# A change to a kernel

A Trainium2 kernel in Tile. Each change is traced through the code before it is run; then its result is given, and at the end why.

## The inputs

From the reference program:

~~~python
kernel_name = 'mk_decoder_postln_d1_seqx_r4_4fc5f6'
~~~

The reference program's inputs, by name, type and shape:

~~~text
x: float32 [2, 512, 1024]
ctx_4096: float32 [2, 1024, 1024]
L0_attn_wq: float32 [4096, 1024]
L0_attn_wk: float32 [1024, 1024]
L0_attn_wv: float32 [1024, 1024]
L0_attn_wo: float32 [1024, 4096]
L0_xattn_x1_scale: float32 [1]
L0_xattn_x1_zp: float32 [1]
L0_xattn_x2_scale: float32 [1]
L0_xattn_x2_zp: float32 [1]
L0_ffn_w_gate: float32 [2752, 1024]
L0_ffn_w_up: float32 [2752, 1024]
L0_ffn_w_down: float32 [1024, 2752]
~~~

## The kernel

This version passes the check below. Parts that the changes do not touch are left out, as marked.

~~~python
from contextlib import ExitStack
import concourse.bass as bass
import concourse.tile as tile
from concourse import mybir
from concourse.bass import ts
from concourse.masks import make_identity
from concourse._compat import with_exitstack
F32 = mybir.dt.float32
BF16 = mybir.dt.bfloat16
I32 = mybir.dt.int32
F32R = mybir.dt.float32r
AF = mybir.ActivationFunctionType
ALU = mybir.AluOpType
AX = mybir.AxisListType
PSUM = bass.MemoryType.PSUM
P = 128
B = 2
N = 512
NT = B * N
D = 1024
KC = D // P
NTT = NT // P
TPB = N // P
NQ = 32
NKV = 8
G = NQ // NKV
M = 1024
INTER = 2752
NCHUNK = INTER // P
REST = INTER - NCHUNK * P
HALF = 512
BLOCK = P // G
KH = KC // 2
NH = N // 2
Q4 = D // 4
LN_EPS = 1e-5
QSCALE = P ** -0.5
# ... lines 38 to 43 stand in the diff
    r0 = pool.tile([P, 1], F32, tag="ln_r0", name="ln_r0")
    nc.vector.reciprocal(r0, sd)
    c = pool.tile([P, 1], F32, tag="ln_c", name="ln_c")
    nc.vector.scalar_tensor_tensor(c, r0, r0, ve, ALU.mult, ALU.mult)
    nc.vector.tensor_scalar(c, c, -0.5, 1.5, ALU.mult, ALU.add)
    r = pool.tile([P, 1], F32, tag="ln_r", name="ln_r")
    nc.vector.tensor_tensor(r, r0, c, ALU.mult)
    return r
def layer_norm(nc, pool, x):
    stats = pool.tile([P, 2, 6], F32, tag="ln_stats", name="ln_stats")
    for h in range(2):
        nc.vector.bn_stats(stats[:, h, :], x[:, ts(h, HALF)])
# ... lines 56 to 60 left out
    nc.vector.tensor_scalar(x, x, mv[:, 0:1], r, ALU.subtract, ALU.mult)
def strassen_right(nc, pool, x, name):
    b11, b12, b21, b22 = (x[:, ts(k, KH), ts(n, NH)] for k in range(2) for n in range(2))
    t = pool.tile([P, 4, KH, NH], F32, tag="t", name=name)
    t1, t2, t3, t4 = (t[:, k] for k in range(4))
# ... lines 66 to 70 left out
def strassen_left(nc, tc, pool, w, name):
    a11, a12, a21, a22 = (w[:, h, ts(k, KH)] for h in range(2) for k in range(2))
    s = pool.tile([P, 3, KH, P], F32, tag="s", name=name)
    s1, s2, s4 = (s[:, k] for k in range(3))
# ... lines 75 to 79 left out
def strassen(nc, spaces, work, left, right, outs, name):
    c11, c12, c21, c22 = outs
    def like(y):
        return y if len(c11.shape) == 2 else y.rearrange("p (k c) -> p k c", c=c11.shape[2])
    def product(ps, k, start):
        for c in range(KH):
            nc.tensor.matmul(ps, left[k - 1][:, c, :], right[k - 1][:, c, :],
                             start=start and c == 0, stop=c == KH - 1, skip_group_check=True)
    def bank(k):
        return spaces[k // 2].tile([P, NH], F32, tag="p", name=f"prod{k}_{name}")
    p1, u2, u3 = (work.tile([P, NH], F32, tag=f"st{k}", name=f"st{k}_{name}", bufs=1) for k in range(3))
    one, two = bank(0), bank(1)
    product(one, 1, True)
    nc.scalar.copy(p1, one)
    yield
    product(two, 6, True)
    nc.vector.tensor_tensor(u2, two, p1, ALU.add)
    yield
    roomy = spaces[0] is not spaces[1]
    if roomy:
        three = bank(2)
        product(three, 5, True)
        yield
    product(one, 2, False)
    nc.scalar.copy(c11, like(one))
    yield
    product(two, 7, False)
    nc.vector.tensor_tensor(u3, two, p1, ALU.add)
    yield
    if roomy:
        nc.vector.tensor_tensor(c22, like(three), like(u3), ALU.add)
        four = bank(3)
        product(four, 4, True)
        nc.vector.tensor_tensor(c21, like(four), like(u3), ALU.add)
        yield
    else:
        three = bank(2)
        product(three, 5, True)
        nc.vector.tensor_tensor(c22, like(three), like(u3), ALU.add)
        yield
        product(two, 4, False)
        nc.vector.tensor_tensor(c21, like(two), like(p1), ALU.add)
        yield
    product(three, 3, False)
    nc.vector.tensor_tensor(c12, like(three), like(u2), ALU.add)
    yield
class Background:
    def __init__(self):
        self.queue = []
    def add(self, steps, share=1):
        self.queue.append([steps, share, 0])
    def step(self):
        while self.queue:
            item = self.queue[0]
# ... lines 134 to 136 left out
            try:
                next(item[0])
                return
            except StopIteration:
                self.queue.pop(0)
    def drain(self):
        while self.queue:
            for _ in self.queue.pop(0)[0]:
                pass
def attention(nc, tc, consts, xbuf, tpool, wpool, ps_p, ps_y, dram, kept, complete, between):
    ident, mask_i, keep_cur = consts
    xT_d, wq_d, wk_d, wv_d = dram
    with ExitStack() as ctx:
        qpool = ctx.enter_context(tc.tile_pool(name="a_q", bufs=2))
        kvpool = ctx.enter_context(tc.tile_pool(name="a_kv", bufs=2))
# ... lines 152 to 158 stand in the diff
        order = [(b, g, j) for b, g in groups for j in range(PAIRS)]
        weights, lefts, right = {}, {}, {}
        def load_weight(n):
            if n >= len(order):
                return
            _, g, j = order[n]
            w = wpool.tile([P, 2, KC, P], F32, tag="w", name=f"w_{n}")
            for h in range(2):
                src = (wv_d if h else wk_d)[g] if j == 0 else wq_d[g * G + 2 * (j - 1) + h]
                nc.sync.dma_start(out=w[:, h], in_=src)
            weights[n] = w
        def prepare(n):
            if n < len(order):
                lefts[n] = strassen_left(nc, tc, wpool, weights[n], f"s_{n}")
        def load_x(b):
            xT = xbuf.tile([P, KC, N], F32, tag=f"x{b}", name=f"xT{b}")
            for c in range(KC):
                if b == 0 and c in (0, 1, 3, 5):
                    these = slice(c, c + (1 if c == 0 else 3 if c == 5 else 2))
                    for h, src in enumerate((wk_d, wv_d)):
                        nc.sync.dma_start(out=weights[0][:, h, these], in_=src[0][:, these])
                queue = nc.scalar if b == 0 else nc.sync
# ... lines 181 to 183 left out
        weights[0] = wpool.tile([P, 2, KC, P], F32, tag="w", name="w_0")
        x0 = load_x(0)
        load_weight(1)
        qT, kT, vT, v, vd = {}, {}, {}, {}, {}
# ... lines 188 to 201 left out
        def project(n):
            b, g, j = order[n]
            if j == 0:
                c1 = kT[b, g] = kvpool.tile([P, N], F32, tag="kT", name=f"kT_{n}")
                c2 = vT[b, g] = kvpool.tile([P, N], F32, tag="vT", name=f"vT_{n}", bufs=1)
            else:
                if j == 1:
                    qT[b, g] = qpool.tile([P, N // BLOCK, G, BLOCK], F32, tag="qT", name=f"qT_{b}_{g}")
# ... lines 210 to 214 left out
            outs = [c[:, ts(half, c.shape[1] // 2)] for c in (c1, c2) for half in range(2)]
            for k, _ in enumerate(strassen(nc, (ps_p, ps_y if b == 0 else ps_p), work, lefts.pop(n), right[b], outs, n)):
                if k == 4:
                    prepare(n + 1)
                elif k == 6:
                    load_weight(n + 2)
                yield
        def transpose_v(b, g):
            ps = ps_t.tile([P, TPB, P], F32, tag="t", name=f"vtr_{b}_{g}")
            for i in range(TPB):
                nc.tensor.transpose(ps[:, i, :], vT[b, g][:, ts(i, P)], ident)
            v[b, g] = kvpool.tile([P, TPB, P], F32, tag="v", name=f"v_{b}_{g}")
            nc.scalar.copy(v[b, g], ps)
            vd[b, g] = kvpool.tile([P, TPB - 1, P], F32, tag="vd", name=f"vd_{b}_{g}")
            nc.vector.tensor_tensor(vd[b, g], v[b, g][:, 1:], v[b, g][:, : TPB - 1], ALU.subtract)
        def pieces(m):
            b, g = groups[m]
            for j in range(PAIRS):
                yield from project(m * PAIRS + j)
# ... lines 234 to 263 stand in the diff
            total = work.tile([P, G], F32, tag="total", name=f"total_{b}_{g}_{i}")
            for h in range(G):
                nc.scalar.activation(
                    s[:, h, :], s[:, h, :], AF.Exp, bias=top[:, h : h + 1], scale=QSCALE,
                    accum_out=total[:, h : h + 1],
                )
            inv = work.tile([P, G], F32, tag="inv", name=f"inv_{b}_{g}_{i}")
            nc.vector.reciprocal(inv, total)
            nc.vector.tensor_tensor(s, s, inv.unsqueeze(2).to_broadcast([P, G, P]), ALU.mult)
            return s
        def transpose_p(b, g, i, s):
            ps = ps_t.tile([P, G, P], F32, tag="t", name=f"pt_{b}_{g}_{i}")
            for c in range(G):
                nc.tensor.transpose(ps[:, :, ts(c, BLOCK)], s[:, c, :], ident)
            cur = work.tile([P, G, P], F32, tag="cur", name=f"cur_{b}_{g}_{i}", bufs=1)
            if i == 0:
                nc.vector.tensor_copy(cur, ps)
                return cur, None
            both = work.tile([P, G, P], F32, tag="both", name=f"both_{b}_{g}_{i}", bufs=1)
# ... lines 283 to 289 stand in the diff
                return
# ... lines 291 to 324 stand in the diff
        for m, (b, g) in enumerate(groups):
            if m + 1 == NKV:
                x1 = load_x(1)
# ... lines 328 to 359 stand in the diff
        load(n)
    yield
    x = respool.tile([P, TPB, D], F32, tag="xres", name=f"xres{b}")
# ... lines 363 to 412 stand in the diff
        self.ident, self.ident_bf, self.ones_bf = consts
        self.sc_d = sc_d
        self.a2, self.base = {}, {}
    def constants(self):
        nc, sc_d, one = self.nc, self.sc_d, self.pools[0]
        self.par = par = one.tile([P, 4], F32, tag="par", name="par")
        for k in range(4):
            nc.sync.dma_start(out=par[:, k : k + 1], in_=sc_d[k].partition_broadcast(P))
        self.inv = inv = one.tile([P, 4], F32, tag="inv", name="inv")
        self.tc.keep_in_program_order(nc.vector.reciprocal(inv[:, 0:1], par[:, 0:1]))
        nc.vector.reciprocal(inv[:, 2:3], par[:, 2:3])
        self.s12 = one.tile([P, 1], F32, tag="s12", name="s12")
        nc.vector.tensor_tensor(self.s12, par[:, 0:1], par[:, 2:3], ALU.mult)
        self.c12 = c12 = one.tile([P, 2], F32, tag="c12", name="c12")
        for k in range(2):
            nc.vector.tensor_scalar(c12[:, k : k + 1], par[:, 2 * k + 1 : 2 * k + 2], -1.0, QMID, ALU.mult, ALU.add)
        self.kcc = one.tile([P, 1], F32, tag="kcc", name="kcc")
        nc.vector.scalar_tensor_tensor(self.kcc, c12[:, 0:1], float(M), c12[:, 1:2], ALU.mult, ALU.mult)
        self.down = one.tile([P, 1], F32, tag="down", name="down")
        self.tc.keep_in_program_order(nc.vector.memset(self.down, -(RND + QMID)))
# ... lines 433 to 441 left out
    def whole(self, out, tmp, total=None):
        return self.nc.scalar.activation(out, tmp, AF.Identity, bias=self.down, accum_out=total)
    def context(self, b):
        nc = self.nc
        one, raw, work, ps_p = self.pools
# ... lines 447 to 449 left out
        for c in range(KC):
            r = raw.tile([P, D], F32, tag="raw", name=f"raw_{b}_{c}")
            nc.sync.dma_start(out=r, in_=self.ctx_d[b, ts(c, P), :])
            a = one.tile([P, D], BF16, tag=f"a2_{c}", name=f"a2_{b}_{c}")
            self.quantise(r, 1, r)
            yield
            self.tc.keep_in_program_order(self.whole(a, r))
            a2.append(a)
            yield
        base = self.base[b] = one.tile([P, D], F32, tag="base", name=f"base_{b}")
        for e in range(2):
            pairs = raw.tile([P, KC // 2, HALF], BF16, tag="raw", name=f"pairs_{b}_{e}")
            for c in range(KC // 2):
                first, second = (a2[2 * c + k][:, ts(e, HALF)] for k in range(2))
                add = nc.vector.tensor_tensor(pairs[:, c], first, second, ALU.add)
                if c == 0:
                    self.tc.keep_in_program_order(add)
            ps = ps_p.tile([P, HALF], F32, tag="p", name=f"cs_{b}_{e}")
            for c in range(KC // 2):
                nc.tensor.matmul(ps, self.ones_bf, pairs[:, c], start=c == 0, stop=c == KC // 2 - 1)
            nc.vector.tensor_scalar(base[:, ts(e, HALF)], ps, self.c12[:, 0:1], self.kcc, ALU.mult, ALU.add)
        yield
# ... lines 472 to 479 stand in the diff
            layer_norm(nc, work, x)
            tmp = raw.tile([P, D], F32, tag="raw", name=f"tmp_{t}")
            a1 = work.tile([P, D], BF16, tag="a1", name=f"a1_{t}", bufs=1)
            rows = work.tile([P, 1], F32, tag="rows", name=f"rows_{t}")
            self.quantise(x, 0, tmp)
            self.whole(a1, tmp, rows)
            nc.vector.tensor_tensor(rows, rows, self.c12[:, 1:2], ALU.mult)
            yield
            a1T = work.tile([P, KC, P], BF16, tag="a1T", name=f"a1T_{t}", bufs=1)
            ps = ps_p.tile([P, KC, P], BF16, tag="p", name=f"q_{t}")
            for c in range(KC):
                nc.tensor.transpose(ps[:, c, :], a1[:, ts(c, P)], self.ident_bf)
            nc.scalar.copy(a1T, ps)
            yield
            for e in range(2):
                half = ts(e, HALF)
                ps = ps_p.tile([P, HALF], F32, tag="p", name=f"m_{t}_{e}")
                for c in range(KC):
                    nc.tensor.matmul(ps, a1T[:, c, :], a2[c][:, half], start=c == 0, stop=c == KC - 1)
# ... lines 499 to 501 left out
            yield
            for e in range(2):
                ps = ps_p.tile([P, KC // 2, P], F32, tag="p", name=f"x2_{t}_{e}")
                for c in range(KC // 2):
                    nc.tensor.transpose(ps[:, c, :], x[:, ts(e * (KC // 2) + c, P)], self.ident)
                nc.scalar.copy(x2T[:, ts(e, KC // 2), ts(i, P)], ps)
            if t in self.spill:
                nc.sync.dma_start(out=self.spill[t], in_=x)
            yield
def load_factors(nc, pool, gate_up, m, name):
    wgu_d, rest_d, sums = gate_up
    w = pool.tile([P, 4, KH, P], F32, tag="w", name=f"wgu_{name}")
    if m == NCHUNK:
        rest = w[:, 0:2].rearrange("p a c i -> p (a c) i")
        nc.sync.dma_start(out=rest, in_=rest_d)
        return rest
    s = pool.tile([P, 3, KH, P], F32, tag="s", name=f"sgu_{name}")
    nc.sync.dma_start(out=w[:, 0:2], in_=wgu_d[m, :, 0].rearrange("p (j c) i -> p j c i", j=2))
    nc.sync.dma_start(out=s, in_=sums[m][:, 0:3])
# ... lines 521 to 535 stand in the diff
        units = [(b, m) for b in range(B) for m in range(PER)]
        held_from = len(units) - HELD
        acc, raw, halves, acts = {}, {}, {}, {}
        def load_unit(u):
            if u < len(units) and u not in left:
                left[u] = load_factors(nc, wpool, gate_up, units[u][1], u)
        def load_down(u):
            m = units[u][1]
            w = raw[u] = wdp.tile([P, D], F32, tag="wd", name=f"wd_{u}", bufs=1)
            rows = P if m < NCHUNK else REST
            if rows < P:
                nc.gpsimd.memset(w[rows:], 0.0)
            nc.sync.dma_start(out=w[:rows], in_=wd_d[m * P : m * P + rows, :])
        def split(u):
            slot = (u - PER) % 8 if u >= PER else 0
            if slot in (3, 4):
                if slot == 3:
                    room_x.append(xbuf.tile([P, 4, D], F32R, tag="x0", name=f"halves_{u}"))
                hi, lo = (room_x[-1][:, 2 * (slot - 3) + k] for k in range(2))
            else:
                places = [(wdp, "hi"), (wdp, "lo")]
# ... lines 557 to 563 stand in the diff
            nc.vector.tensor_tensor(lo, raw[u], hi.bitcast(F32), ALU.subtract)
            halves[u] = (hi, lo)
        def activate(u, g, up):
            if u < PER:
                act = acts[u] = inter.tile([P, N], F32R, tag="act", name=f"act_{u}")
            else:
                act = acts[u] = one_pool.tile([P, N], F32R, tag=f"a2_{(u - PER) % 8}", name=f"act_{u}")
            a = work.tile([P, N], F32, tag="a", name=f"sg_{u}")
# ... lines 572 to 575 left out
            a = work.tile([P, N], F32, tag="a", name=f"mag_{u}")
            r = work.tile([P, N], F32, tag="r", name=f"rnd_{u}", bufs=1)
            nc.scalar.activation(a, g, AF.Abs)
            nc.scalar.activation(g, g, AF.Sign)
            nc.vector.tensor_scalar(r, a, RND, RND, ALU.add, ALU.subtract)
            nc.vector.tensor_tensor(a, r, a, ALU.is_gt)
            nc.vector.tensor_tensor(r, r, a, ALU.subtract)
            nc.vector.tensor_tensor(act, r, g, ALU.mult)
        def gate_up_tiles(u):
            return [work.tile([P, N], F32, tag=tag, name=f"{tag}_{u}") for tag in ("g", "u")]
        def rest_unit(u, b):
# ... lines 587 to 593 stand in the diff
            nc.scalar.copy(up[:REST], ps[REST:])
            activate(u, g, up)
        def down_parts(ps, us, i, e, start, stop):
            parts = [(acts[v], half) for v in us for half in halves[v]]
            for k, (act, half) in enumerate(parts):
                nc.tensor.matmul(ps, act[:, ts(i, P)], half[:, ts(e, HALF)],
                                 start=start and k == 0, stop=stop and k == len(parts) - 1)
        def down(us, i, e):
            b, m = units[us[0]]
            t = b * TPB + i
            ps = ps_d.tile([P, HALF], F32, tag="d", name=f"d_{us[0]}_{i}_{e}")
            down_parts(ps, us, i, e, True, True)
            if m == 0:
                if e == 0:
                    acc[t] = accp.tile([P, D], F32, tag=f"acc{i}", name=f"acc{t}")
                nc.vector.tensor_copy(acc[t][:, ts(e, HALF)], ps)
            else:
                nc.vector.tensor_tensor(acc[t][:, ts(e, HALF)], ps, acc[t][:, ts(e, HALF)], ALU.add)
            if us[-1] % PER == NCHUNK and e == 1:
                x = stream.tile([P, 2, HALF], F32, tag="right", name=f"fin_x_{t}").rearrange("p a b -> p (a b)")
                nc.sync.dma_start(out=x, in_=spill[t])
                ends.append((t, x))
        def whole_numbers(r, m, a, sign, sums):
            for k, y in enumerate(sums):
                part = ts(k, y.shape[-1])
# ... lines 619 to 624 left out
        def finish(t, x, sums=None):
            if sums is None:
                sums = [acc[t]]
                a = wdp.tile([P, D], F32, tag="wd", name=f"fin_{t}", bufs=1)
                rm = raw_pool.tile([P, 2, D], BF16, tag="raw", name=f"fin_r_{t}")
# ... lines 630 to 648 left out
        def room(t):
            w = wpool.tile([P, 2 * D], F32, tag="w", name=f"fin_{t}")
            rm = w[:, D:].bitcast(BF16).rearrange("p (k d) -> p k d", k=2)
            return w[:, :D], rm, wpool.tile([P, D], BF16, tag="s", name=f"fin_s_{t}")
        def finish_last(t, x, sums):
            a, rm, sign = room(t)
            stats = work.tile([P, 2, 6], F32, tag="stats", name="stats", bufs=1)
            for k, y in enumerate(sums):
                part = ts(k, HALF)
# ... lines 658 to 663 left out
            ve = work.tile([P, 1], F32, tag="ve", name=f"ve_{t}")
            nc.vector.tensor_scalar(ve, mv[:, 1:2], LN_EPS, None, ALU.add)
            rs = inverse_root(nc, work, ve)
            shift = work.tile([P, 1], F32, tag="shift", name=f"shift_{t}")
            nc.vector.scalar_tensor_tensor(shift, mv[:, 0:1], -1.0, rs, ALU.mult, ALU.mult)
            one, two = x[:, :HALF], x[:, HALF:]
            nc.scalar.activation(one, one, AF.Identity, bias=shift, scale=rs)
            nc.vector.tensor_scalar(two, two, mv[:, 0:1], rs, ALU.subtract, ALU.mult)
            nc.scalar.dma_start(out=out[ts(t, P), :HALF], in_=one)
            nc.sync.dma_start(out=out[ts(t, P), HALF:], in_=two)
        todo, since, ends, room_x = [], [], [], []
        for u, (b, m) in enumerate(units):
            load_down(u)
            load_unit(u + 1)
            if m == NCHUNK:
                if b == 0:
                    finish_between()
                    right[1] = strassen_right(nc, tpool, x2T[1], "t2_1")
                rest_unit(u, b)
# ... lines 683 to 689 stand in the diff
                        todo = []
                    between(k)
                    if k in (2, 5) and ends:
                        norm(*finish(*ends.pop(0)))
                activate(u, g, up)
            split(u)
            since.append(u)
            if u < held_from and (len(since) == (4 if b else 2) or u + 1 == held_from):
                assert not todo
                todo = [(since, i, e) for i in range(TPB) for e in range(2)]
# ... lines 700 to 703 left out
        for i in range(TPB):
            t, ps = TPB + i, []
            for e in range(2):
                pool, tag = (ps_d, "d") if i % 2 == 0 else (ps_p, "p")
                ps.append(pool.tile([P, HALF], F32, tag=tag, name=f"d_last_{i}_{e}"))
                nc.tensor.matmul(ps[e], ident, acc[t][:, ts(e, HALF)], start=True, stop=False)
# ... lines 710 to 715 left out
            if i < TPB - 1:
                ended.append(finish(t, xres[t], ps))
            if i:
                norm(*ended.pop(0))
        finish_last(t, xres[t], ps)
@with_exitstack
# ... lines 722 to 749 stand in the diff
    tpool = ctx.enter_context(tc.tile_pool(name="tpool", bufs=1))
    scratch = ctx.enter_context(tc.tile_pool(name="scratch", bufs=1, space=bass.MemoryType.DRAM))
    pools = (
        ctx.enter_context(tc.tile_pool(name="b_one", bufs=1)),
        ctx.enter_context(tc.tile_pool(name="b_raw", bufs=1)),
        ctx.enter_context(tc.tile_pool(name="b_work", bufs=2)),
# ... lines 756 to 786 stand in the diff
            nc.vector.tensor_tensor(b12, b22, b12, ALU.subtract)
# ... lines 788 to 810 stand in the diff
            nc.vector.tensor_tensor(a21, a11, a21, ALU.subtract)
# ... lines 812 to 833 stand in the diff
        for u in range(2):
            if u not in left:
# ... lines 836 to 852 stand in the diff
        behind.drain()
# ... lines 854 to 860 stand in the diff
    from concourse.bass_utils import run_bass_kernel_spmd
    a = {k: np.asarray(v) for k, v in inputs.items()}
    x = a["x"].reshape(NT, D)
    def heads(w, n):
        return w.reshape(n, P, KC, P).transpose(0, 3, 2, 1)
    gu = np.stack([a["L0_ffn_w_gate"], a["L0_ffn_w_up"]]).reshape(2, INTER, KC, P)
    wgu = gu[:, : NCHUNK * P].reshape(2, NCHUNK, P, KC, P).transpose(1, 4, 0, 3, 2)
    wgu_rest = gu[:, NCHUNK * P :].reshape(2 * REST, KC, P).transpose(2, 1, 0)
    wd = a["L0_ffn_w_down"].T
    arrays = {
        "x": x,
        "xT": x.T,
        "ctx": a["ctx_4096"],
        "wq": heads(a["L0_attn_wq"], NQ),
        "wk": heads(a["L0_attn_wk"], NKV),
        "wv": heads(a["L0_attn_wv"], NKV),
        "wo": a["L0_attn_wo"].T.reshape(NKV, 2, 2, P, 2, HALF).transpose(1, 4, 3, 0, 2, 5).reshape(4, P, NKV, 2, HALF),
        "s1": a["L0_xattn_x1_scale"],
# ... lines 879 to 896 left out
~~~

## The check

Each version is built for the chip and then run in the instruction-level simulator with its race detector on. The run must end, and the outputs must be finite and agree with the reference within bounds. A version can fail by a data race, a semaphore race, a deadlock, NaN or inf, wrong values, a read of memory that it has not written, or a refusal by the build. The simulator fills memory that was never written with NaN and refuses most reads of bytes that still belong to an earlier tile. Tile gives a tile its slot at its first write; tiles of one tag take their slots in the order in which the code first writes them, while other ready work may be reordered; a deadlock over slots is found when the kernel is built.

## Change 1, to the kernel above

~~~diff
--- before.py
+++ after.py
@@ -38,6 +38,8 @@
 RND = 8388608.0
 QMID = 128.0
 MASKED = -3.0e38
+HQ = HALF // 2
+SLOT = {1: 0, 2: 1, 3: 6, 4: 3, 5: 4, 6: 5, 7: 2}
 def inverse_root(nc, pool, ve):
     sd = pool.tile([P, 1], F32, tag="ln_sd", name="ln_sd")
     nc.scalar.activation(sd, ve, AF.Sqrt)
@@ -152,7 +154,7 @@
         work = ctx.enter_context(tc.tile_pool(name="a_work", bufs=2))
         ps_s = ctx.enter_context(tc.tile_pool(name="ps_s", bufs=1, space=PSUM))
         ps_t = ctx.enter_context(tc.tile_pool(name="ps_t", bufs=1, space=PSUM))
-        ps_o = ctx.enter_context(tc.tile_pool(name="ps_o", bufs=1, space=PSUM))
+        factors = ctx.enter_context(tc.tile_pool(name="a_factors", bufs=1)).tile([P, 7, 7, P], F32, tag="factors", name="factors")
         groups = [(b, g) for b in range(B) for g in range(NKV)]
         STEPS = 6
         PAIRS = 1 + G // 2
@@ -234,30 +236,33 @@
                 if j == 0:
                     transpose_v(b, g)
                     yield
-        def scores(b, g, i):
+        def scores(b, g, i, meanwhile):
             s = work.tile([P, G, P], F32, tag="s", name=f"s_{b}_{g}_{i}")
-            ps = ps_s.tile([P, G, 2 * P // BLOCK, BLOCK], F32, tag="s", name=f"ps_{b}_{g}_{i}")
-            for c in range(G):
-                at = i * P + c * BLOCK
-                cut = max(P - at, 0)
-                nc.tensor.matmul(
-                    ps[:, c, cut // BLOCK : G + 1].rearrange("p d w -> p (d w)"),
-                    qT[b, g][:, G * i + c].rearrange("p h w -> p (h w)"),
-                    kT[b, g][:, at - P + cut : at + BLOCK], start=True, stop=True,
-                )
-            blocks = s.rearrange("p c (k w) -> p (c k) w", w=BLOCK)
-            mixed = blocks[:, 0:16:5]
             if i == 0:
                 nc.gpsimd.memset(s, MASKED)
-            else:
-                nc.scalar.copy(mixed, ps[:, :, 0])
-            for d in range(1, G):
-                if i:
-                    nc.scalar.copy(blocks[:, d:16:5][:, : G - d], ps[:, : G - d, d])
-                nc.scalar.copy(blocks[:, 16 - 4 * d : 16 : 5][:, :d], ps[:, G - d :, d])
-            nc.vector.copy_predicated(
-                mixed, mask_i.unsqueeze(1).to_broadcast([P, G, BLOCK]), ps[:, :, G]
-            )
+            for pair in range(G // 2):
+                ps = ps_s.tile([P, 2, 2 * P // BLOCK, BLOCK], F32, tag="s", name=f"ps_{b}_{g}_{i}_{pair}")
+                for k in range(2):
+                    c = 2 * pair + k
+                    at = i * P + c * BLOCK
+                    cut = max(P - at, 0)
+                    nc.tensor.matmul(
+                        ps[:, k, cut // BLOCK : G + 1].rearrange("p d w -> p (d w)"),
+                        qT[b, g][:, G * i + c].rearrange("p h w -> p (h w)"),
+                        kT[b, g][:, at - P + cut : at + BLOCK], start=True, stop=True,
+                    )
+                for k in range(2):
+                    c = 2 * pair + k
+                    if i:
+                        nc.scalar.copy(s[:, c, c * BLOCK :], ps[:, k, : G - c].rearrange("p d w -> p (d w)"))
+                    if c:
+                        nc.scalar.copy(s[:, c, : c * BLOCK], ps[:, k, G - c : G].rearrange("p d w -> p (d w)"))
+                mixed = s.rearrange("p c (k w) -> p (c k) w", w=BLOCK)[:, 10 * pair : 10 * pair + 6 : 5]
+                nc.vector.copy_predicated(
+                    mixed, mask_i.unsqueeze(1).to_broadcast([P, 2, BLOCK]), ps[:, :, G]
+                )
+                if pair == 0:
+                    meanwhile()
             top = work.tile([P, G], F32, tag="top", name=f"top_{b}_{g}_{i}")
             nc.vector.tensor_reduce(top, s, AX.X, ALU.max)
             nc.vector.tensor_scalar(top, top, -QSCALE, None, ALU.mult)
@@ -283,7 +288,6 @@
             nc.vector.tensor_tensor(cur, ps, keep_cur.unsqueeze(1).to_broadcast([P, G, P]), ALU.mult)
             nc.scalar.copy(both, ps)
             return cur, both
-        outputs = {}
         def weigh(pending, meanwhile):
             if pending is None:
                 meanwhile()
@@ -291,34 +295,31 @@
             b, g, i, s = pending
             cur, both = transpose_p(b, g, i, s)
             meanwhile()
-            ps = ps_o.tile([P, G, P], F32, tag="o", name=f"o_{b}_{g}_{i}")
+            ps = ps_t.tile([P, G, P], F32, tag="t", name=f"o_{b}_{g}_{i}")
             if i == 0:
                 nc.tensor.matmul(ps, v[b, g][:, 0, :], cur, start=True, stop=True)
             else:
                 nc.tensor.matmul(ps, v[b, g][:, i - 1, :], both, start=True, stop=False)
                 nc.tensor.matmul(ps, vd[b, g][:, i - 1, :], cur, start=False, stop=True)
             half, place = divmod(i, 2)
-            if place == 0:
-                outputs[b, g, half] = work.tile([P, 2, 2, NH], F32, tag=f"oT{half}", name=f"oT_{b}_{g}_{half}", bufs=2 - half)
-            nc.scalar.copy(outputs[b, g, half][:, :, :, ts(place, P)], ps.rearrange("p (k j) t -> p k j t", k=2))
-            if i == TPB - 1:
-                keep(b, g)
-                if g == NKV - 1:
-                    complete.add(b)
-        def keep(b, g):
-            a11, a12, a21, a22 = (outputs[b, g, h][:, k] for h in range(2) for k in range(2))
-            t = work.tile([P, 3, 2, NH], F32, tag="oS", name=f"oS_{b}_{g}", bufs=1)
-            s4, s1, s2 = (t[:, k] for k in range(3))
-            nc.vector.tensor_tensor(s1, a21, a22, ALU.add)
+            nc.scalar.copy(factors[:, 2 * half : 2 * half + 2, 2 * place : 2 * place + 2],
+                           ps.rearrange("p (k j) t -> p k j t", k=2))
+            if place:
+                keep(b, g, half)
+            if i == TPB - 1 and g == NKV - 1:
+                complete.add(b)
+        def left_sums(a11, a12, a21, a22, s1, s2, s4):
+            tc.keep_in_program_order(nc.vector.tensor_tensor(s1, a21, a22, ALU.add))
             nc.vector.tensor_tensor(s2, s1, a11, ALU.subtract)
             nc.vector.tensor_tensor(a21, a11, a21, ALU.subtract)
             nc.vector.tensor_tensor(s4, a12, s2, ALU.subtract)
-            to = kept[b]
-            nc.sync.dma_start(out=to[:, 0:2, g], in_=outputs[b, g, 0])
-            nc.sync.dma_start(out=to[:, 3, g], in_=a22)
-            nc.sync.dma_start(out=to[:, 4:6, g], in_=t[:, 1:3])
-            nc.sync.dma_start(out=to[:, 6, g], in_=a21)
-            nc.sync.dma_start(out=to[:, 2, g], in_=s4)
+        def keep(b, g, half):
+            own = slice(2 * half, 2 * half + 2)
+            left_sums(*(factors[:, own, k] for k in range(7)))
+            if half:
+                left_sums(*(factors[:, k] for k in range(7)))
+            for k in (3, 4, 5, 2, 6) if half else (0, 1):
+                nc.sync.dma_start(out=kept[b][:, g, k], in_=factors[:, k])
         for _ in pieces(0):
             pass
         pending = None
@@ -328,32 +329,50 @@
                 right[1] = strassen_right(nc, tpool, x1, "t_1")
             rest = pieces(m + 1) if m + 1 < len(groups) else iter(())
             for i in range(TPB):
-                s = scores(b, g, i)
-                weigh(pending, lambda: next(rest, None) or between(b, g, i))
-                pending = b, g, i, s
-                for _ in range(STEPS - 1):
+                def other():
                     next(rest, None)
                     between(b, g, i)
+                s = scores(b, g, i, other)
+                weigh(pending, other)
+                pending = b, g, i, s
+                for _ in range(STEPS - 2):
+                    other()
             for _ in rest:
                 pass
         weigh(pending, lambda: between(B - 1, NKV - 1, TPB))
-def project_out(nc, b, xres, spaces, psum, kept, complete, wo_d, sums, x_d):
+def project_out(nc, tc, b, xres, spaces, psum, kept, complete, wo_d, sums, x_d, gap):
     respool, stream, work = spaces
     LAST = NKV - 1
-    steps = [(q, k, s) for q in range(2) for k in (1, 6, 2, 7, 5, 4, 3) for s in range(LAST + 1)]
-    steps[: 2 * NKV] = [(0, k, s) for k in (1, 6) for s in range(LAST)] + [(0, k, LAST) for k in (1, 6)]
-    AHEAD = 3
-    loaded = {}
+    grow = {1: (True, ((0, 1), (1, 0), (1, 1))), 2: (False, ((0, 0),)), 6: (True, ((0, 1),)),
+            7: (False, ((1, 1),)), 4: (False, ((1, 0),)), 5: (True, ((1, 1),)), 3: (False, ((0, 1),))}
+    steps = [(k, g) for k in grow for g in range(NKV)]
+    AHEAD = 2
+    loaded, rights = {}, {}
     def load(n):
         if n >= len(steps):
             return
-        q, k, s = steps[n]
-        left = stream.tile([P, 2, P], F32, tag="left", name=f"ol_{b}_{n}")
-        nc.sync.dma_start(out=left, in_=kept[:, k - 1, s, :, ts(q, P)])
-        right = stream.tile([P, 2, HALF], F32, tag="right", name=f"or_{b}_{n}")
+        k, g = steps[n]
+        left = stream.tile([P, 7, P], F32, tag="left", name=f"ol_{b}_{n}")
+        nc.sync.dma_start(out=left, in_=kept[:, g, SLOT[k]])
+        right = stream.tile([P, 2, 2, HQ], F32, tag="right", name=f"or_{b}_{n}")
         src = wo_d[(0, 2, 3)[k - 1]] if k <= 3 else sums[:, k - 4]
-        nc.sync.dma_start(out=right, in_=src[:, s])
+        nc.sync.dma_start(out=right.rearrange("p j e c -> p j (e c)"), in_=src[:, g])
         loaded[n] = left, right
+    def right_sums(n):
+        if n >= len(steps):
+            yield
+            return
+        right = loaded[n][1]
+        b11, b12, b21, b22 = (right[:, j, e] for j in range(2) for e in range(2))
+        t = stream.tile([P, 3, HQ], F32, tag="sums", name=f"ot_{b}_{n}", bufs=2)
+        t1, t2, t4 = (t[:, j] for j in range(3))
+        tc.keep_in_program_order(nc.vector.tensor_tensor(t1, b12, b11, ALU.subtract))
+        nc.vector.tensor_tensor(t2, b22, t1, ALU.subtract)
+        yield
+        tc.keep_in_program_order(nc.vector.tensor_tensor(b12, b22, b12, ALU.subtract))
+        nc.vector.tensor_tensor(t4, b21, t2, ALU.subtract)
+        rights[n] = dict(zip(range(1, 8), (b11, b21, b22, t4, t1, t2, b12)))
+        yield
     while b and (b - 1, "tokens") not in complete:
         yield
     for n in range(AHEAD):
@@ -363,50 +382,56 @@
     for i in range(TPB):
         nc.sync.dma_start(out=x[:, i], in_=x_d[ts(b * TPB + i, P), :])
         xres[b * TPB + i] = x[:, i]
-    for n, (q, k, s) in enumerate(steps):
-        while n + AHEAD < len(steps) and steps[n + AHEAD][2] == LAST and b not in complete:
+    for _ in right_sums(0):
+        yield
+    banks = [psum.tile([P, 2, HQ], F32, tag="p", name=f"y{k}_{b}") for k in range(4)]
+    places = {1: (0, 0), 6: (0, 1), 7: (1, 0), 2: (2, 0), 3: (2, 1), 4: (3, 0), 5: (3, 1)}
+    order = list(places)
+    def read(k):
+        w = work.tile([P, 4, HQ], F32, tag="y", name=f"yw_{b}_{k}")
+        p1, u4, u2, u3 = (w[:, j] for j in range(4))
+        q1, q6, q7, q5 = banks[0][:, 0], banks[0][:, 1], banks[1][:, 0], banks[3][:, 1]
+        add = lambda out, in0, in1: nc.vector.tensor_tensor(out, in0, in1, ALU.add)
+        nc.scalar.copy(p1, q1)
+        tc.keep_in_program_order(add(u2, q6, p1))
+        add(u3, q7, u2)
+        add(u4, q5, u2)
+        rows = w[:, 0:2], u3.unsqueeze(1).to_broadcast([P, 2, HQ])
+        grown = banks[2], banks[3]
+        to = [[x[:, 2 * h + q, ts(e, HALF)].rearrange("p (e c) -> p e c", e=2) for q in range(2)] for h, e in grow[k][1]]
+        if len(to) == 1:
+            for q in range(2):
+                add(to[0][q], grown[q], to[0][q])
+            for q in range(2):
+                add(to[0][q], rows[q], to[0][q])
+        else:
+            whole = w[:, 0:2], w[:, 2:4]
+            for q in range(2):
+                add(whole[q], grown[q], rows[q])
+            for block in to:
+                for q in range(2):
+                    add(block[q], whole[q], block[q])
+    for n, (k, g) in enumerate(steps):
+        while n + AHEAD < len(steps) and steps[n + AHEAD][1] == LAST and b not in complete:
             yield
         load(n + AHEAD)
-        left, right = loaded.pop(n)
-        if s == 0:
-            if k in (1, 6, 5):
-                ps = psum.tile([P, HALF], F32, tag="p", name=f"y_{b}_{n}")
-                if k == 1:
-                    one = ps
-                    p1, u2, u3 = (work.tile([P, HALF], F32, tag=f"y{j}", name=f"y{j}_{b}_{n}") for j in range(3))
-                elif k == 6:
-                    two = ps
-                else:
-                    three = ps
-        ps = one if k in (1, 2) else three if k in (5, 3) else two
-        for c in range(2):
-            nc.tensor.matmul(
-                ps, left[:, c], right[:, c],
-                start=k in (1, 6, 5) and s == 0 and c == 0, stop=s == LAST and c == 1,
-                skip_group_check=True,
-            )
-        if s == LAST:
-            c11, c12, c21, c22 = (x[:, 2 * h + q, ts(e, HALF)] for h in range(2) for e in range(2))
-            add = lambda out, in0, in1: nc.vector.tensor_tensor(out, in0, in1, ALU.add)
-            if k == 1:
-                nc.scalar.copy(p1, one)
-            elif k == 6:
-                add(u2, two, p1)
-            elif k == 2:
-                add(c11, one, c11)
-            elif k == 7:
-                add(u3, two, p1)
-            elif k == 5:
-                add(u3, three, u3)
-                add(c22, u3, c22)
-            elif k == 4:
-                add(p1, two, p1)
-                add(c21, p1, c21)
-            else:
-                add(u2, three, u2)
-                add(c12, u2, c12)
-                complete.add((b, q))
-        yield
+        left, mine = loaded.pop(n)[0], rights.pop(n)
+        following = right_sums(n + 1)
+        for part in (order[:4], order[4:]):
+            for j in part:
+                bank, half = places[j]
+                nc.tensor.matmul(
+                    banks[bank][:, half], left[:, SLOT[j]], mine[j],
+                    start=grow[k][0] and g == 0 and half == 0, stop=g == LAST, skip_group_check=True,
+                )
+            next(following, None)
+            if g == LAST and part[-1] == order[-1]:
+                read(k)
+                if k in (5, 3):
+                    complete.add((b, 1 if k == 5 else 0))
+                for _ in range(gap):
+                    yield
+            yield
 class Cross:
     def __init__(self, tc, consts, pools, xres, ctx_d, sc_d, spill):
         self.tc, self.nc, self.pools, self.xres, self.ctx_d, self.spill = tc, tc.nc, pools, xres, ctx_d, spill
@@ -472,8 +497,8 @@
     def tokens(self, b, x2T, complete):
         nc, a2, base = self.nc, self.a2[b], self.base[b]
         one, raw, work, ps_p = self.pools
-        for i in (0, 2, 1, 3):
-            while (b, i % 2) not in complete:
+        for i in (2, 3, 0, 1):
+            while (b, i // 2) not in complete:
                 yield
             t = b * TPB + i
             x = self.xres[t]
@@ -521,15 +546,13 @@
     nc.sync.dma_start(out=w[:, 2], in_=wgu_d[m, :, 1, KH:])
     nc.sync.dma_start(out=w[:, 3], in_=sums[m][:, 3])
     return w[:, 0], w[:, 1], s[:, 2], w[:, 2], s[:, 0], s[:, 1], w[:, 3]
-def feed_forward(nc, tc, ident, xres, spill, x2T, xbuf, tpool, wpool, left, right, gate_up, wd_d, pools, stream, out, between, finish_between):
+def feed_forward(nc, tc, ident, xres, spill, x2T, xbuf, tpool, wpool, left, right, gate_up, wd_d, pools, stream, y_work, ps_y, out, between, finish_between):
     one_pool, raw_pool, b_work, ps_p = pools
     with ExitStack() as ctx:
         accp = ctx.enter_context(tc.tile_pool(name="c_acc", bufs=1))
         work = ctx.enter_context(tc.tile_pool(name="c_work", bufs=2))
-        inter = ctx.enter_context(tc.tile_pool(name="c_inter", bufs=5))
+        inter = ctx.enter_context(tc.tile_pool(name="c_inter", bufs=3))
         wdp = ctx.enter_context(tc.tile_pool(name="c_wd", bufs=3))
-        ps_gu = ctx.enter_context(tc.tile_pool(name="ps_gu", bufs=2, space=PSUM))
-        ps_hu = ctx.enter_context(tc.tile_pool(name="ps_hu", bufs=2, space=PSUM))
         ps_d = ctx.enter_context(tc.tile_pool(name="ps_d", bufs=2, space=PSUM))
         PER = NCHUNK + 1
         HELD = 8
@@ -557,7 +580,7 @@
                 if slot == 5:
                     places = [(one_pool, "base"), (raw_pool, "raw")]
                 elif slot > 5:
-                    places = [(stream, "right")] * 2
+                    places = [(stream, "right"), (stream, "right") if slot == 6 else (y_work, "y")]
                 hi, lo = (pool.tile([P, D], F32R, tag=tag, name=f"{name}_{u}")
                           for name, (pool, tag) in zip(("hi", "lo"), places))
             nc.scalar.copy(hi, raw[u])
@@ -587,7 +610,7 @@
             g, up = gate_up_tiles(u)
             nc.gpsimd.memset(g[REST:], 0.0)
             nc.gpsimd.memset(up[REST:], 0.0)
-            ps = ps_gu.tile([P, N], F32, tag="p", name=f"rest_{u}")
+            ps = ps_p.tile([P, N], F32, tag="p", name=f"rest_{u}")
             for c in range(KC):
                 nc.tensor.matmul(ps, left[u][:, c], x2T[b][:, c], start=c == 0, stop=c == KC - 1)
             nc.scalar.copy(g[:REST], ps[:REST])
@@ -683,7 +706,7 @@
             else:
                 g, up = gate_up_tiles(u)
                 outs = g[:, :NH], g[:, NH:], up[:, :NH], up[:, NH:]
-                for k, _ in enumerate(strassen(nc, (ps_gu, ps_hu), work, left.pop(u), right[b], outs, u)):
+                for k, _ in enumerate(strassen(nc, (ps_p, ps_y if b else ps_p), work, left.pop(u), right[b], outs, u)):
                     if k == (0 if m == 0 else 3):
                         for args in todo:
                             down(*args)
@@ -722,28 +745,29 @@
 def decoder_layer(ctx, tc, x, xT, ctx_kv, wq, wk, wv, wo, s1, z1, s2, z2, wgu, wgu_rest, wd, out):
     nc = tc.nc
     const = ctx.enter_context(tc.tile_pool(name="const", bufs=1))
-    resid = ctx.enter_context(tc.tile_pool(name="resid", bufs=1))
-    stream = ctx.enter_context(tc.tile_pool(name="stream", bufs=4))
-    y_work = ctx.enter_context(tc.tile_pool(name="y_work", bufs=1))
     ident = const.tile([P, P], F32, tag="ident", name="ident")
     make_identity(nc, ident)
     ident_bf = const.tile([P, P], BF16, tag="ident_bf", name="ident_bf")
     nc.vector.tensor_copy(ident_bf, ident)
     ones_bf = const.tile([P, P], BF16, tag="ones_bf", name="ones_bf")
     nc.gpsimd.memset(ones_bf, 1.0)
-    ones = const.tile([P, P], F32, tag="ones", name="ones")
-    nc.gpsimd.memset(ones, 1.0)
-    mask = const.tile([P, P], F32, tag="mask", name="mask")
-    nc.gpsimd.affine_select(
-        out=mask, in_=ones, compare_op=ALU.is_ge, fill=0.0, base=0, pattern=[[-1, P]], channel_multiplier=1
-    )
     mask_i = const.tile([P, BLOCK], I32, tag="mask_i", name="mask_i")
-    for h in range(G):
-        nc.vector.tensor_copy(mask_i[ts(h, BLOCK)], mask[ts(h, BLOCK), ts(h, BLOCK)])
     keep_cur = const.tile([P, P], F32, tag="keep_cur", name="keep_cur")
-    nc.gpsimd.affine_select(
-        out=keep_cur, in_=ones, compare_op=ALU.is_ge, fill=0.0, base=0, pattern=[[1, P]], channel_multiplier=-1
-    )
+    with tc.tile_pool(name="masks", bufs=1) as masks:
+        ones = masks.tile([P, P], F32, tag="ones", name="ones")
+        nc.gpsimd.memset(ones, 1.0)
+        mask = masks.tile([P, P], F32, tag="mask", name="mask")
+        nc.gpsimd.affine_select(
+            out=mask, in_=ones, compare_op=ALU.is_ge, fill=0.0, base=0, pattern=[[-1, P]], channel_multiplier=1
+        )
+        for h in range(G):
+            nc.vector.tensor_copy(mask_i[ts(h, BLOCK)], mask[ts(h, BLOCK), ts(h, BLOCK)])
+        nc.gpsimd.affine_select(
+            out=keep_cur, in_=ones, compare_op=ALU.is_ge, fill=0.0, base=0, pattern=[[1, P]], channel_multiplier=-1
+        )
+    resid = ctx.enter_context(tc.tile_pool(name="resid", bufs=1))
+    stream = ctx.enter_context(tc.tile_pool(name="stream", bufs=3))
+    y_work = ctx.enter_context(tc.tile_pool(name="y_work", bufs=1))
     xres = {}
     xbuf = ctx.enter_context(tc.tile_pool(name="xbuf", bufs=1))
     wpool = ctx.enter_context(tc.tile_pool(name="weights", bufs=2))
@@ -756,31 +780,32 @@
         ctx.enter_context(tc.tile_pool(name="ps_p", bufs=2, space=PSUM)),
     )
     spill = {t: scratch.tile([P, D], F32, tag=f"spill{t}", name=f"spill{t}") for t in range(TPB)}
-    kept = [scratch.tile([P, 7, NKV, 2, NH], F32, tag=f"kept{b}", name=f"kept{b}") for b in range(B)]
+    kept = [scratch.tile([P, NKV, 7, 7, P], F32, tag=f"kept{b}", name=f"kept{b}") for b in range(B)]
+    ps_y = ctx.enter_context(tc.tile_pool(name="ps_y", bufs=4, space=PSUM))
     cross = Cross(tc, (ident, ident_bf, ones_bf), pools, xres, ctx_kv, (s1, z1, s2, z2), spill)
     behind, aside, ahead = Background(), Background(), Background()
     x2T, sums, complete = {}, [], set()
     gate_up = wgu, wgu_rest, sums
     wo_sums = scratch.tile([P, 4, NKV, 2, HALF], F32, tag="wo_sums", name="wo_sums")
-    def output(b, psum):
-        return project_out(nc, b, xres, (resid, stream, y_work), psum, kept[b], complete, wo, wo_sums, x)
+    def output(b):
+        return project_out(nc, tc, b, xres, (resid, stream, y_work), ps_y, kept[b], complete, wo, wo_sums, x, 2 if b else 4)
     def cross_tokens(b):
+        while ahead.queue:
+            yield
         x2T[b] = xbuf.tile([P, KC, N], F32, tag=f"x{b}", name=f"x2T{b}")
         yield from cross.tokens(b, x2T[b], complete)
         complete.add((b, "tokens"))
-    def sum_output_weights(pool):
+    def weights_room(in_first):
+        return (stream, "right") if in_first else (pools[1], "raw")
+    def sum_output_weights():
         steps = [(g, j, q) for g in range(NKV) for j in range(2) for q in range(2)]
-        def load(g, j, q):
-            w = pool.tile([P, 4, Q4], F32, tag="w", name=f"wo_{g}_{j}_{q}")
+        for n, (g, j, q) in enumerate(steps):
+            pool, tag = weights_room(in_first[0])
+            w = pool.tile([P, 4, Q4], F32, tag=tag, name=f"wo_{g}_{j}_{q}")
             nc.sync.dma_start(out=w, in_=wo[:, :, g, j, ts(q, Q4)].rearrange("k p e -> p k e"))
-            return w
-        ahead = load(*steps[0])
-        for n, (g, j, q) in enumerate(steps):
-            w = ahead
-            if n + 1 < len(steps):
-                ahead = load(*steps[n + 1])
+            yield
             b11, b12, b21, b22 = (w[:, k] for k in range(4))
-            t = pool.tile([P, 3, Q4], F32, tag="s", name=f"wo_sum_{g}_{j}_{q}")
+            t = stream.tile([P, 3, Q4], F32, tag="sums", name=f"wo_sum_{g}_{j}_{q}", bufs=2)
             t4, t1, t2 = (t[:, k] for k in range(3))
             tc.keep_in_program_order(nc.vector.tensor_tensor(t1, b12, b11, ALU.subtract))
             nc.vector.tensor_tensor(t2, b22, t1, ALU.subtract)
@@ -788,23 +813,17 @@
             nc.vector.tensor_tensor(t4, b21, t2, ALU.subtract)
             nc.sync.dma_start(out=wo_sums[:, 0:3, g, j, ts(q, Q4)], in_=t)
             nc.sync.dma_start(out=wo_sums[:, 3, g, j, ts(q, Q4)], in_=b12)
-            yield
-    def sum_weights(pool):
-        steps = [(m, k) for m in range(NCHUNK) for k in range(0, KH, 2)]
-        def load(m, k):
-            w = pool.tile([P, 2, 2, 2, P], F32, tag="w", name=f"raw_{m}_{k}")
+    def sum_weights():
+        for m, k in [(m, k) for m in range(NCHUNK) for k in range(0, KH, 2)]:
+            pool, tag = weights_room(in_first[0])
+            w = pool.tile([P, 2, 2, 2, P], F32, tag=tag, name=f"raw_{m}_{k}")
             src = wgu[m].rearrange("p h (j c) i -> p (h j) c i", j=2)
             nc.sync.dma_start(out=w.rearrange("p h j c i -> p (h j) c i"), in_=src[:, :, k : k + 2])
-            return w
-        ahead = load(*steps[0])
-        for n, (m, k) in enumerate(steps):
-            w = ahead
-            if n + 1 < len(steps):
-                ahead = load(*steps[n + 1])
+            yield
             if k == 0:
                 sums.append(scratch.tile([P, 4, KH, P], F32, tag=f"sums{m}", name=f"sums{m}"))
             a11, a12, a21, a22 = (w[:, h, j] for h in range(2) for j in range(2))
-            s = pool.tile([P, 3, 2, P], F32, tag="s", name=f"sum_{m}_{k}")
+            s = stream.tile([P, 3, 2, P], F32, tag="sums", name=f"sum_{m}_{k}", bufs=2)
             s1_, s2_, s4_ = (s[:, q] for q in range(3))
             tc.keep_in_program_order(nc.vector.tensor_tensor(s1_, a21, a22, ALU.add))
             nc.vector.tensor_tensor(s2_, s1_, a11, ALU.subtract)
@@ -812,22 +831,23 @@
             nc.vector.tensor_tensor(s4_, a12, s2_, ALU.subtract)
             nc.sync.dma_start(out=sums[m][:, 0:3, k : k + 2], in_=s)
             nc.sync.dma_start(out=sums[m][:, 3, k : k + 2], in_=a21)
-            yield
     def in_attention(b, g, i):
         calls[0] += 1
         place = calls[0] % 6
         if (b, g, i, place) == (0, 2, 0, 1):
             behind.add(cross.context(0), 5)
+        if (b, g, i, place) == (1, 0, 0, 1):
+            in_first[0] = False
         if (b, g, i, place) == (1, 0, 1, 1):
-            behind.add(output(0, ps_y))
-            behind.add(output(1, pools[3]))
+            behind.add(output(0))
+            behind.add(output(1))
             aside.add(cross_tokens(0))
         behind.step()
-        if place == 0:
+        if place in (0, 2, 4) if b else place == 0:
             aside.step()
-            if b and g == NKV - 1:
-                prepare_feed_forward()
-        if (place == 0 and (b or g or i)) or (place == 3 and b == 0 and i % 2):
+        if place == 0 and b and g == NKV - 1:
+            prepare_feed_forward()
+        if (place == 0 and (b or g or i)) or (place == 3 and i % 2):
             ahead.step()
     left, right = {}, {}
     def prepare_feed_forward():
@@ -836,17 +856,16 @@
                 left[u] = load_factors(nc, wpool, gate_up, u, u)
         if not right and (0, "tokens") in complete:
             right[0] = strassen_right(nc, tpool, x2T[0], "t2_0")
-    calls = [0]
-    with tc.tile_pool(name="s_prep", bufs=2) as prep, tc.tile_pool(name="ps_y", bufs=2, space=PSUM) as ps_y:
-        ahead.add(sum_output_weights(prep))
-        ahead.add(sum_weights(prep))
-        attention(nc, tc, (ident, mask_i, keep_cur), xbuf, tpool, wpool, pools[3], ps_y,
-                  (xT, wq, wk, wv), kept, complete, in_attention)
-        aside.drain()
-        ahead.drain()
+    calls, in_first = [0], [True]
+    ahead.add(sum_output_weights())
+    ahead.add(sum_weights())
+    attention(nc, tc, (ident, mask_i, keep_cur), xbuf, tpool, wpool, pools[3], ps_y,
+              (xT, wq, wk, wv), kept, complete, in_attention)
+    aside.drain()
+    ahead.drain()
     prepare_feed_forward()
     def in_feed_forward(k):
-        if k in (1, 5):
+        if k in (1, 3, 5):
             aside.step()
         behind.step()
     def finish_between():
@@ -854,7 +873,7 @@
         aside.drain()
     aside.add(cross.context(1))
     aside.add(cross_tokens(1))
-    feed_forward(nc, tc, ident, xres, spill, x2T, xbuf, tpool, wpool, left, right, gate_up, wd, pools, stream, out, in_feed_forward, finish_between)
+    feed_forward(nc, tc, ident, xres, spill, x2T, xbuf, tpool, wpool, left, right, gate_up, wd, pools, stream, y_work, ps_y, out, in_feed_forward, finish_between)
 def kernel(**inputs):
     import numpy as np
     import concourse.bacc as bacc
~~~

### Trace

1. Inventory, in diff order.
- Constants `HQ`=256 and `SLOT`.
- `ps_o` (one PSUM bank) goes; `factors` [P,7,7,P], 25088 B, comes.
- `scores` works in two pairs through a one-bank `ps_s` tile and calls `meanwhile` between them.
- `weigh` puts `o` on `ps_t` tag "t"; `keep` runs per half and stores to `kept` [P,NKV,7,7,P].
- The group loop still makes its `between` calls, through `other`.
- `project_out` becomes two-level, with four `ps_y` banks and stream tags "left", "right" and "sums".
- `tokens` runs in order 2,3,0,1.
- `feed_forward` uses `ps_p`/`ps_y`; `inter` has 3 slots; one `lo` goes to tag "y".
- Masks get a temporary pool, and `stream` has 3 slots.
- The ahead work uses "right", then "raw", plus "sums". Step rates change.

2. PSUM. Attention: `ps_p` 2, `ps_y` 4, `ps_s` 1 (2·8·32·4 = 2048 B), `ps_t` 1, which is 8 banks. Feed-forward: 2+4 and `ps_d` 2, again 8. It fits exactly.

3. `scores`. For c the copy `s[:, c, c*BLOCK:]` takes `ps[:, k, : G - c]`: c=3 gives 32 columns from one block; c=0 gives 128 from four. `s[:, c, : c*BLOCK]` takes blocks G-c..G-1. The old index 16-4d+5c' lands on row c=G-d+c', column c', the same map. At i=0 the matmul writes blocks 4-c..4, exactly those read; the rest is MASKED. The diagonal slice `10*pair : 10*pair+6 : 5` hits blocks 0,5 and 10,15. Pair 1 reuses the bank after pair 0's readers, which Tile orders.

4. Left factors. i=0..3 gives (half, place) = (0,0),(0,1),(1,0),(1,1), written to outer 2·half+k, inner 2·place+j. After i=1 inner slots 4,5,6 and the changed 2 are made for outer 0,1; after i=3 for outer 2,3, then the outer sums over all seven inner slots. Every slot is written before `dma_start(out=kept[b][:, g, k]...)`. `SLOT` maps 3 to s4 (6), 7 to the changed a21 (2), 5 to s1 (4) and 6 to s2 (5), matching the order that `load_factors` returns.

5. Is the outer algebra right? `grow` restarts at 1, 6, 5. P1 goes to three blocks; P1+P2 to c11; P6 to c12; P6+P7 to c22; P6+P7+P4 to c21; P5 to c22; P5+P3 to c12. The sums equal the old formulas. Inside `read`, p1+q2, u4+q3, u3+q4 and u3+q5 are the same four. Rights are (b11,b21,b22,t4,t1,t2,b12), correct.

6. Accumulation bits. Half 0 of every bank is issued before half 1, and `start` needs `half == 0`. The Trainium skill's PSUM page says a starting matmul clears the bits of the whole bank, so the half-1 group then overwrites and later adds on its own columns. For k=2, 7, 4, 3 nothing starts and sums grow, as intended.

7. For k=1, `add(whole[1], grown[1], rows[1])` writes w[:,2:4] while reading w[:,3] broadcast. Is a value lost? The first 256 outputs go to w[:,2]; the second 256 read w[:,3] at the very element then written. The VectorE page gives `tensor_tensor` no two-port mode, so there is no split half. Nothing is overwritten before its last read.

8. `kept[1]` read too early? Count calls from b=1, 24 per group. Output 0 begins at call 7; its 142 yields put the final `read` at 144. Tokens 2 and 3 finish earlier. Aside steps fall on even calls, so tokens 0 and 1 take 144..158 and `(0,"tokens")` is added at 160. Output 1 starts at 161, loading g=0,1; step 0 falls at 163 and step 4, loading g=6, at 171. The last half of g=6 is kept in `weigh` at (1,7,0) after its `meanwhile`, call 170. The write is thus traced before call 171, by one call. The g=7 load is held by `b not in complete`.

9. Aside waits on `ahead.queue`. Ahead has 32+42 steps and empties on the 75th; 47 occur in b=0, so it ends in b=1, g=4. `aside.drain()` cannot spin, assuming default share steps each call (lines 134 to 136 are left out).

10. "sums" has two slots. At call 9 part one of step 0 runs, t_1 takes slot two, and the ahead step asks for a third tile. It needs t_0 freed by part two, traced at call 10. Does part two wait on the ahead operation? It uses `mine`, made at call 8, loaded `left`, and banks 2 and 3; the traced work in between is one `rest` step. No dependence returns to the ahead tile, and other ready work may pass it. No cycle.

11. "right": output holds n, n+1, n+2, three slots. Ahead's last "right" tile is consumed at call 6, before output 0. In feed-forward four `fin_x` tiles meet three slots; the fourth load waits for `finish` and `norm` of the first, which need only the first. Slots 6 and 7 need three "right" tiles and the "y" tile, 4096 B each, after output 1 was drained.

12. `inter` at 3: b=0 pairs are read at k=3 of the next unit (the last pair at k=0), before its `activate`, so at most two older tiles are live. For b=0 the strassen shares `ps_p` with cross work; a cross tile waits on `one`'s last copy, which does not depend on it. Output 1 has `ps_y` to itself then.

13. Space. Attention: -1024+8704-2048-18432+25088-14336 = -2048 B. Feed-forward: stream +8704, "y" -2048, constants -1024, inter -4096, +1536 B. Printed feed-forward tags sum near 223104 B plus `b_work`; the old attention sum was near 222208 B plus the same `b_work`, and it was accepted. The new peak is about 900 B above it. With about 4.8 KB for `b_work` this is near 227.9 KB, below the partition's 229376 B, of which the DMA scratch takes a part; hidden tags keep the total from being exact.

14. Token order: `(b,1)` is set after k=5, when c21 and c22 are whole; `(b,0)` after k=3. Tiles 2,3 then 0,1 match.

15. Nothing found fails. The riskiest access is the g=6 load of `kept[1]`, closed by `keep` preceding call 171; next comes the feed-forward space margin. The forecast is a pass.

Verdict before the run: it passes the check (chance of passing: 75 in 100).

### Result

The version passed the check. It also gave the right result on a Trainium2 chip.

## Why change 1 passed

A near version deadlocked:

~~~text
DeadlockException: Deadlock detected!
Tile wd_30_11818 (needed by I-11819, InstDMACopy from kernel.py::571) is waiting for a slot of tag 'wd' of pool 'c_wd' (bufs=1); all of that tag's slots are held by wd_29_11748.
Tile lo_29_11815 (needed by I-11817, InstTensorTensor from kernel.py::587) is waiting for a slot of tag 'right' of pool 'stream' (bufs=3); all of that tag's slots are held by hi_28_11744, hi_29_11814, lo_28_11745.
Tile d_26_1_0_11873 (needed by I-11874, InstMatmult from kernel.py::622) is waiting for a slot of tag 'd' of pool 'ps_d' (bufs=2); all of that tag's slots are held by d_26_0_0_11853, d_26_0_1_11863.
[cut]
~~~

From that version to this one:

~~~diff
--- before.py
+++ after.py
@@ -547,5 +547,5 @@
     nc.sync.dma_start(out=w[:, 3], in_=sums[m][:, 3])
     return w[:, 0], w[:, 1], s[:, 2], w[:, 2], s[:, 0], s[:, 1], w[:, 3]
-def feed_forward(nc, tc, ident, xres, spill, x2T, xbuf, tpool, wpool, left, right, gate_up, wd_d, pools, stream, ps_y, out, between, finish_between):
+def feed_forward(nc, tc, ident, xres, spill, x2T, xbuf, tpool, wpool, left, right, gate_up, wd_d, pools, stream, y_work, ps_y, out, between, finish_between):
     one_pool, raw_pool, b_work, ps_p = pools
     with ExitStack() as ctx:
@@ -581,5 +581,5 @@
                     places = [(one_pool, "base"), (raw_pool, "raw")]
                 elif slot > 5:
-                    places = [(stream, "right")] * 2
+                    places = [(stream, "right"), (stream, "right") if slot == 6 else (y_work, "y")]
                 hi, lo = (pool.tile([P, D], F32R, tag=tag, name=f"{name}_{u}")
                           for name, (pool, tag) in zip(("hi", "lo"), places))
@@ -874,5 +874,5 @@
     aside.add(cross.context(1))
     aside.add(cross_tokens(1))
-    feed_forward(nc, tc, ident, xres, spill, x2T, xbuf, tpool, wpool, left, right, gate_up, wd, pools, stream, ps_y, out, in_feed_forward, finish_between)
+    feed_forward(nc, tc, ident, xres, spill, x2T, xbuf, tpool, wpool, left, right, gate_up, wd, pools, stream, y_work, ps_y, out, in_feed_forward, finish_between)
 def kernel(**inputs):
     import numpy as np
~~~

The riskiest place is `split`, since `stream` went from 4 slots to 3. `PER` = 22, so units 28 and 29 have slots 6 and 7, and their `hi` and `lo` tiles are four live tiles. The passing line `places = [(stream, "right"), (stream, "right") if slot == 6 else (y_work, "y")]` puts three on "right" and `lo_29` on "y".

In the near version all four went to "right". The message shows the cycle: `lo_29` waits, with `hi_28`, `lo_28` and `hi_29` holding every slot. Units 26 to 29 form one group of `down`, and `down_parts` reads both halves of all four units. So the three holders are released only after matmuls that need `lo_29`. The tiles `d_26_0_0` and `d_26_0_1` stay held, and `wd_30` waits for `wd_29`, which the `lo_29` subtract reads.

The "y" slot fits: 4·256·4 = 4096 B, the size of a [P, D] F32R tile. Its other users, outputs 0 and 1, have ended by `behind.drain()` in `finish_between`, before unit 28. Units 36 and 37 repeat slots 6 and 7 after group 26 to 29 has been consumed in unit 30.

The rule is Tile's slot rule, seen in the code and message. The near version gives no program, so nothing reaches a chip.

The trace in hindsight. Step 11 decided it: "three "right" tiles and the "y" tile". It counts the tiles but does not follow the `down` group that would close the cycle.

Step 8 is false in "its 142 yields": 1 + 2 + 112 + 28 = 143. So "final `read` at 144" is 145, output 1 starts at 163, step 0 falls at 166 and step 4 at 174. The load of g=6 follows `keep` by about four calls, not "by one call"; the order still holds.

Step 10 is false in "At call 9 part one of step 0 runs": it is call 10, and `mine` is made at call 9. No ahead step falls on call 10, and the one at call 9 comes before t_1. The case of two output tiles and an ahead tile first comes at call 12, with t_1 and t_2, and part two of step 1 frees t_1 at call 13; the argument carries over.

Steps 8 and 9 lean on left-out lines, and step 13's total on left-out tags. The result settles the space doubt.

To carry over. When a change lowers `bufs` of a tag that other code borrows, count the borrowed tiles that must be live together until one group of readers runs, and check that they fit the slots left.
